# A change to a kernel

A Trainium2 kernel in raw Bass. Each change is traced through the code before it is run; then its result is given, and at the end why.

## The reference

~~~python
import numpy as np
import jax
import jax.numpy as jnp
def _softmax(x, axis=-1):
    return jax.nn.softmax(x, axis=axis)
def _gelu(x):
    return jax.nn.gelu(x, approximate=True)
def _silu(x):
    return jax.nn.silu(x)
def _sigmoid(x):
    return jax.nn.sigmoid(x)
def _layernorm(x, axis=-1, eps=1e-05):
    m = jnp.mean(x, axis=axis, keepdims=True)
    v = jnp.var(x, axis=axis, keepdims=True)
    return (x - m) / jnp.sqrt(v + eps)
def _scatter_add(tgt, idx, src, axis=0):
    return tgt.at[idx].add(src)
def _segment_sum(src, seg, n):
    return jax.ops.segment_sum(src, seg, n)
kernel_name = 'mk_gnn_resnorm_d2_gnn_r64_f6167a'
def setup_inputs(seed: int=0):
    np.random.seed(seed)
    _w = jnp.asarray
    def _rec_inputs():
        import jax
        import jax.numpy as jnp
        _gk = jax.random.key(seed)
        x = -0.000202 + 1 * jax.random.normal(jax.random.fold_in(_gk, 1), (50000, 128), jnp.float32)
        _s = jax.random.randint(jax.random.fold_in(_gk, 2), (6250,), 0, 50000, jnp.int32)
        _d = jax.random.randint(jax.random.fold_in(_gk, 3), (6250,), 0, 50000, jnp.int32)
        _loop = jnp.arange(50000, dtype=jnp.int32)
        src = jnp.concatenate([_s, _d, _loop])
        dst = jnp.concatenate([_d, _s, _loop])
        _o = jnp.argsort(dst, stable=True)
        src = src[_o]
        dst = dst[_o]
        return (x, src, dst)
    x, src, dst = _rec_inputs()
    def _L0_gnn_setup():
        import jax, jax.numpy as jnp
        import numpy as np
        N_NODES = 50000
        N_EDGES = 9375
        D = 128
        def _graphconv(h, src_idx, dst_idx, W, b, n_nodes):
            ones = jnp.ones_like(src_idx, dtype=h.dtype)
            deg_out = jax.ops.segment_sum(ones, src_idx, num_segments=n_nodes)
            deg_in = jax.ops.segment_sum(ones, dst_idx, num_segments=n_nodes)
            norm_src = jax.lax.rsqrt(jnp.maximum(deg_out, 1.0))
            norm_dst = jax.lax.rsqrt(jnp.maximum(deg_in, 1.0))
            hs = h * norm_src[:, None]
            msgs = hs[src_idx]
            agg = jax.ops.segment_sum(msgs, dst_idx, num_segments=n_nodes)
            return agg * norm_dst[:, None] @ W + b
        key = jax.random.key(seed)
        ks = jax.random.split(key, 6)
        x = jax.random.normal(ks[0], (N_NODES, D), dtype=jnp.float32)
        src_idx = jax.random.randint(ks[1], (N_EDGES,), 0, N_NODES, dtype=jnp.int64)
        dst_idx = jax.random.randint(ks[2], (N_EDGES,), 0, N_NODES, dtype=jnp.int64)
        W1 = jax.random.normal(ks[3], (D, D), dtype=jnp.float32) * (1.0 / np.sqrt(D))
        b1 = jnp.zeros((D,), dtype=jnp.float32)
        W2 = jax.random.normal(ks[4], (D, D), dtype=jnp.float32) * (1.0 / np.sqrt(D))
        b2 = jnp.zeros((D,), dtype=jnp.float32)
        return {'x': x, 'src_idx': src_idx, 'dst_idx': dst_idx, 'W1': W1, 'b1': b1, 'W2': W2, 'b2': b2}
    _L0_gnn_all = _L0_gnn_setup()
    _L0_gnn_in = {k: v for k, v in _L0_gnn_all.items() if k in ('W1', 'b1', 'W2', 'b2')}
    del _L0_gnn_all
    def _L1_gnn_setup():
        import jax, jax.numpy as jnp
        import numpy as np
        N_NODES = 50000
        N_EDGES = 12500
        D = 128
        def _mlp(h, W1, b1, W2, b2):
            return jax.nn.relu(h @ W1 + b1) @ W2 + b2
        key = jax.random.key(seed)
        ks = jax.random.split(key, 6)
        s = 0.05
        x = jax.random.normal(ks[0], (N_NODES, D), dtype=jnp.float32)
        edge_index = jax.random.randint(ks[1], (2, N_EDGES), 0, N_NODES, dtype=jnp.int64)
        We1 = jax.random.normal(ks[2], (2 * D, D), dtype=jnp.float32) * s
        be1 = jnp.zeros((D,), dtype=jnp.float32)
        We2 = jax.random.normal(ks[3], (D, D), dtype=jnp.float32) * s
        be2 = jnp.zeros((D,), dtype=jnp.float32)
        Wn1 = jax.random.normal(ks[4], (2 * D, D), dtype=jnp.float32) * s
        bn1 = jnp.zeros((D,), dtype=jnp.float32)
        Wn2 = jax.random.normal(ks[5], (D, D), dtype=jnp.float32) * s
        bn2 = jnp.zeros((D,), dtype=jnp.float32)
        return {'x': x, 'edge_index': edge_index, 'We1': We1, 'be1': be1, 'We2': We2, 'be2': be2, 'Wn1': Wn1, 'bn1': bn1, 'Wn2': Wn2, 'bn2': bn2}
    _L1_gnn_all = _L1_gnn_setup()
    _L1_gnn_in = {k: v for k, v in _L1_gnn_all.items() if k in ('We1', 'be1', 'We2', 'be2', 'Wn1', 'bn1', 'Wn2', 'bn2')}
    del _L1_gnn_all
    return {'x': x, 'src': src, 'dst': dst, 'L0_gnn_W1': _L0_gnn_in['W1'], 'L0_gnn_b1': _L0_gnn_in['b1'], 'L0_gnn_W2': _L0_gnn_in['W2'], 'L0_gnn_b2': _L0_gnn_in['b2'], 'L1_gnn_We1': _L1_gnn_in['We1'], 'L1_gnn_be1': _L1_gnn_in['be1'], 'L1_gnn_We2': _L1_gnn_in['We2'], 'L1_gnn_be2': _L1_gnn_in['be2'], 'L1_gnn_Wn1': _L1_gnn_in['Wn1'], 'L1_gnn_bn1': _L1_gnn_in['bn1'], 'L1_gnn_Wn2': _L1_gnn_in['Wn2'], 'L1_gnn_bn2': _L1_gnn_in['bn2']}
def reference(x, src, dst, L0_gnn_W1, L0_gnn_b1, L0_gnn_W2, L0_gnn_b2, L1_gnn_We1, L1_gnn_be1, L1_gnn_We2, L1_gnn_be2, L1_gnn_Wn1, L1_gnn_bn1, L1_gnn_Wn2, L1_gnn_bn2):
    import jax
    import jax.numpy as jnp
    def _L0_gnn_ref(x, src_idx, dst_idx, W1, b1, W2, b2):
        import jax, jax.numpy as jnp
        import numpy as np
        N_NODES = 50000
        N_EDGES = 9375
        D = 128
        def _graphconv(h, src_idx, dst_idx, W, b, n_nodes):
            ones = jnp.ones_like(src_idx, dtype=h.dtype)
            deg_out = jax.ops.segment_sum(ones, src_idx, num_segments=n_nodes)
            deg_in = jax.ops.segment_sum(ones, dst_idx, num_segments=n_nodes)
            norm_src = jax.lax.rsqrt(jnp.maximum(deg_out, 1.0))
            norm_dst = jax.lax.rsqrt(jnp.maximum(deg_in, 1.0))
            hs = h * norm_src[:, None]
            msgs = hs[src_idx]
            agg = jax.ops.segment_sum(msgs, dst_idx, num_segments=n_nodes)
            return agg * norm_dst[:, None] @ W + b
        n = x.shape[0]
        h = jax.nn.relu(_graphconv(x, src_idx, dst_idx, W1, b1, n))
        h = jax.nn.relu(_graphconv(h, src_idx, dst_idx, W2, b2, n))
        return h
    def _L1_gnn_ref(x, edge_index, We1, be1, We2, be2, Wn1, bn1, Wn2, bn2):
        import jax, jax.numpy as jnp
        import numpy as np
        N_NODES = 50000
        N_EDGES = 12500
        D = 128
        def _mlp(h, W1, b1, W2, b2):
            return jax.nn.relu(h @ W1 + b1) @ W2 + b2
        src = edge_index[0]
        dst = edge_index[1]
        e_in = jnp.concatenate([x[src], x[dst]], axis=-1)
        edge_new = _mlp(e_in, We1, be1, We2, be2)
        agg = jax.ops.segment_sum(edge_new, dst, num_segments=x.shape[0])
        mesh_new = _mlp(jnp.concatenate([x, agg], axis=-1), Wn1, bn1, Wn2, bn2)
        return x + mesh_new
    edge_index = jnp.stack([src, dst])
    x = _layernorm(x + _L0_gnn_ref(x, src, dst, L0_gnn_W1, L0_gnn_b1, L0_gnn_W2, L0_gnn_b2), axis=-1)
    x = _layernorm(x + _L1_gnn_ref(x, edge_index, L1_gnn_We1, L1_gnn_be1, L1_gnn_We2, L1_gnn_be2, L1_gnn_Wn1, L1_gnn_bn1, L1_gnn_Wn2, L1_gnn_bn2), axis=-1)
    return x
_drawn_inputs = setup_inputs
def setup_inputs(seed=0):
    import zlib
    import numpy as np
    out = dict(_drawn_inputs(seed))
    spreads = {'L0_gnn_b1': (0.0, 0.1),
     'L0_gnn_b2': (0.0, 0.1),
     'L1_gnn_be1': (0.0, 0.8),
     'L1_gnn_be2': (0.0, 0.54),
     'L1_gnn_bn1': (0.0, 0.433),
     'L1_gnn_bn2': (0.0, 0.1)}
    factors = {}
    for name, (base, spread) in spreads.items():
        noise = np.random.default_rng([zlib.crc32(name.encode()), seed]).standard_normal(out[name].shape)
        drawn = base * np.exp(spread * noise) if base else spread * noise
        out[name] = jnp.asarray(drawn.astype(out[name].dtype))
    for name, factor in factors.items():
        out[name] = (out[name] * factor).astype(out[name].dtype)
    return out
~~~

## The kernel

This version passes the check below. Parts that the changes do not touch are left out, as marked.

~~~python
from contextlib import ExitStack
import concourse.bass as bass
from concourse import mybir
F32 = mybir.dt.float32
BF16 = mybir.dt.bfloat16
I32 = mybir.dt.int32
F16 = mybir.dt.float16
ALU = mybir.AluOpType
ACT = mybir.ActivationFunctionType
P = 128
EPS = 1e-5
def gnn(nc, x, src, dst, W1, b1, W2, b2, We1, be1, We2, be2, Wn1, bn1, Wn2, bn2, out):
    N, D = x.shape
    E = src.shape[0]
    EP = 125
    ET = E // EP
    assert EP * ET == E and D == P
    B = 4
    GN = B * P
    G = -(-N // GN)
    NP = G * GN
    LASTP = (N - (G - 1) * GN) // B
    assert LASTP * B == N - (G - 1) * GN and G % 2 == 0
    TRASH = N
    with ExitStack() as ctx:
        def sb(name, shape, dt=F32):
            return ctx.enter_context(nc.sbuf_tensor(name, shape, dt))
        def ps(name, shape, dt=F32):
            return ctx.enter_context(nc.psum_tensor(name, shape, dt))
        def own(name):
            return ctx.enter_context(nc.semaphore(name))
        def table(name, cols=D):
            return nc.dram_tensor(name, [NP, cols], F32, kind="Internal").ap()
        agg_tab = [table("agg1_tab"), table("agg2_tab"), table("relu_tab")]
        hs_tab = table("hs_tab")
        x1_tab = table("x1_tab")
        norm_tab = nc.dram_tensor("norm_tab", [P * G * B, 1], F32, kind="Internal").ap()
        deg_tab = nc.dram_tensor("deg_tab", [G * B, P], F32, kind="Internal").ap()
        src_i = sb("src_i", [EP, ET], I32)
        dst_i = sb("dst_i", [EP, ET], I32)
        nidx_i = sb("nidx_i", [EP, ET], I32)
        code = [sb(f"code{k}", [EP, ET]) for k in range(4)]
        tmp_i = [sb(f"tmp_i{k}", [EP, ET], I32) for k in range(2)]
        dst_f = sb("dst_f", [EP, ET])
        iota_c = sb("iota_c", [P, G * B], F16)
        iota_p = sb("iota_p", [P, 1])
        trash = sb("trash", [P, 1])
        ident = sb("ident", [P, P])
# ... lines 49 to 54 left out
        nsrc = sb("nsrc", [P, G * B])
        ndst = sb("ndst", [P, G * B])
        rt = sb("rt", [P, G * B])
        degT = sb("degT", [P, 4, P])
        zero = sb("zero", [P, 3584])
        w1 = sb("w1", [P, D]); w2 = sb("w2", [P, D])
        we1a = sb("we1a", [P, D]); we1b = sb("we1b", [P, D]); we2 = sb("we2", [P, D])
        wn1a = sb("wn1a", [P, D]); wn1b = sb("wn1b", [P, D]); wn2 = sb("wn2", [P, D])
# ... lines 63 to 65 left out
        vrow = sb("vrow", [1, D])
        b1b = sb("b1b", [P, D]); b2b = sb("b2b", [P, D]); be1b = sb("be1b", [P, D]); bn2b = sb("bn2b", [P, D])
        col = sb("col", [EP, 4], I32)
        rows = sb("rows", [EP, 2, D])
        nrow = sb("nrow", [EP, 1])
        dstB = sb("dstB", [EP, EP])
        same = sb("same", [EP, EP])
        junk = sb("junk", [EP, EP])
        cnt = sb("cnt", [EP, 4])
        scat_i = sb("scat_i", [EP, 1], I32)
        msg = sb("msg", [EP, D])
        comb = sb("comb", [EP, D])
        edT = sb("edT", [P, 2, EP])
        ga = [sb(f"ga{k}", [P, B, D]) for k in range(2)]
        gx = [sb(f"gx{k}", [P, B, D]) for k in range(2)]
        gd = [sb(f"gd{k}", [1, GN]) for k in range(2)]
        aT = [sb(f"aT{k}", [P, GN]) for k in range(2)]
        xT = [sb(f"xT{k}", [P, GN]) for k in range(2)]
        mT = [sb(f"mT{k}", [P, GN]) for k in range(2)]
        y = [sb(f"y{k}", [P, B, D]) for k in range(2)]
        z = [sb(f"z{k}", [P, B, D]) for k in range(2)]
        go = [sb(f"go{k}", [P, B, D]) for k in range(2)]
        st = sb("st", [P, B, 6]); mv = sb("mv", [P, B, 2]); sd = sb("sd", [P, B]); rs = sb("rs", [P, B])
        eps = sb("eps", [P, 1])
        pA = [ps(f"pA{k}", [P, 512]) for k in range(2)]
# ... lines 91 to 96 left out
        def sem(name):
            return ctx_sem.enter_context(nc.semaphore(name))
# ... lines 99 to 112 left out
        stored = [[sem(f"stored{s}{k}") for k in range(2)] for s in range(3)]
        ctx_sem.close()
        def tiles(eng, body):
            body(0)
            with eng.Fori(1, ET) as t:
                body(t)
        def wait(eng, semaphore, value):
            if not (isinstance(value, int) and value <= 0):
                eng.wait_ge(semaphore, value)
# ... lines 122 to 129 left out
        def rows_of(t, g):
            return t.rearrange("(g p i) d -> g p i d", p=P, i=B)[bass.ds(g, 1)].rearrange("g p i d -> (g p) i d")
        SLOTS = P
        HN = GN // 2
        T = 2 * G
        WIN = HN + SLOTS
        CS = 100
        CW = WIN + CS
        CL = (E - CW) // CS + 1
        KEY = 1 << 16
        win_tab = [nc.dram_tensor(f"win_tab{k}", [CL + 1, CW], I32, kind="Internal").ap() for k in range(2)]
        vpart_tab = nc.dram_tensor("vpart_tab", [6, D], BF16, kind="Internal").ap()
        deg16_tab = nc.dram_tensor("deg16_tab", [G * B, P], BF16, kind="Internal").ap()
# ... lines 143 to 151 left out
        first_win = sb("first_win", [P, 2])
        first_i = sb("first_i", [P, 2], I32)
        my_first = sb("my_first", [P, 2])
        win_i = [sb(f"win_i{k}", [P, 2, CW], I32) for k in range(2)]
        win_f = [sb(f"win_f{k}", [P, 2, CW]) for k in range(2)]
        wa = sb("wa", [P, 2, CW])
        wb = sb("wb", [P, 2, CW])
        keys = sb("keys", [P, 2, SLOTS])
        kT = sb("kT", [P, 2, G], I32)
        t0 = sb("t0", [P, 2, G], I32); t1 = sb("t1", [P, 2, G], I32); t2 = sb("t2", [P, 2, G], I32)
        sidx = sb("sidx", [P, 2, G], I32)
        didx = sb("didx", [P, 2, G], I32)
        nidx = sb("nidx", [P, 2, G], I32)
        dcode = sb("dcode", [P, 2, G])
        srow = sb("srow", [P, 2, G]); scol = sb("scol", [P, 2, G])
        dq = sb("dq", [P, 2, G], BF16)
        di = sb("di", [P, 2, G], BF16)
        iota_b = sb("iota_b", [P, HN], BF16)
        hp = zero[:, 0:G * 32].bitcast(BF16).rearrange("p (g q) -> p g q", g=G)
        hi = sb("hi", [P, G, B], BF16)
        degT16 = sb("degT16", [P, 4, P], BF16)
        wes = sb("wes", [P, D])
# ... lines 174 to 176 left out
        vres = sb("vres", [1, 2, D])
        vp3 = sb("vp3", [3, 2, D], BF16)
        fcol = [sb(f"fcol{r}", [P, 4], I32) for r in range(4)]
        fx = [sb(f"fx{r}", [P, B, D]) for r in range(4)]
        fx2 = [sb(f"fx2{r}", [P, B, D]) for r in range(4)]
        fr = [sb(f"fr{r}", [P, 4, D]) for r in range(4)]
        fn = [sb(f"fn{r}", [P, 2]) for r in range(4)]
        fd = [sb(f"fd{r}", [3, GN], BF16) for r in range(4)]
        fhot = [sb(f"fhot{r}", [P, 2, HN]) for r in range(2)]
        fy = [sb(f"fy{r}", [P, B, D]) for r in range(4)]
        fe = [sb(f"fe{r}", [P, GN]) for r in range(2)]
        fs = [sb(f"fs{r}", [P, GN]) for r in range(2)]
        fm = [sb(f"fm{r}", [P, 2, D]) for r in range(2)]
        fst = [sb(f"fst{r}", [P, B, 6]) for r in range(4)]
        fmv = [sb(f"fmv{r}", [P, B, 2]) for r in range(4)]
        fsd = [sb(f"fsd{r}", [P, B]) for r in range(4)]
        frs = [sb(f"frs{r}", [P, B]) for r in range(4)]
# ... lines 194 to 197 left out
        keys_set = own("keys_set"); keys_turned = own("keys_turned"); slots_set = own("slots_set")
        f_hot = own("f_hot"); f_hist = own("f_hist"); f_hp = own("f_hp"); f_in = own("f_in"); f_recip = own("f_recip"); f_norm = own("f_norm")
        f_degt = own("f_degt"); f_deg16 = own("f_deg16"); f_tabs = own("f_tabs"); f_fuse_pe = own("f_fuse_pe"); f_fuse = own("f_fuse"); f_parts = own("f_parts"); f_parts_in = own("f_parts_in")
        f_clean = own("f_clean")
        class Phase:
            def __init__(self, s):
                def four(name):
                    return [own(f"{name}_{s}_{r}") for r in range(4)]
                self.x_in = four("rows_of_group")
                self.x2_in = four("x_of_group") if s == 1 else None
                self.d_in = four("degrees_of_group") if s == 2 else None
                self.gathered = four("gathered")
                self.stored = [own(f"stored_{s}_{r}") for r in range(2)]
                self.col_set = own(f"col_set_{s}")
                self.hot_set = own(f"hot_set_{s}")
                self.summed = own(f"summed_{s}")
                self.evacuated = own(f"evacuated_{s}")
                self.mixed = own(f"mixed_{s}")
                self.scaled = own(f"scaled_{s}")
                self.rsum = own(f"rsum_{s}")
                self.radd = own(f"radd_{s}")
                self.hid = own(f"hid_{s}")
                self.hidact = own(f"hidact_{s}")
                self.outp = own(f"outp_{s}")
                self.posted = own(f"posted_{s}")
                self.rooted = own(f"rooted_{s}")
                self.recip = own(f"recip_{s}")
                self.inverted = own(f"inverted_{s}")
                self.result = own(f"result_{s}")
        phases = [Phase(s) for s in range(3)]
        LOADS = 2 + 8 + 2 + 4 + 2
        class At:
            def __init__(self, g, r, u):
                self.g, self.r, self.u = g, r, u
                self.b = r % 2
                self.half = 2 * u + r // 2
        def pipeline(eng, body, lead, lag):
            def fixed(j):
                def at(d):
                    g = j + d
                    return At(g, g % 4, g // 4) if 0 <= g < G else None
                return at
            def turning(i, jm):
                def at(d):
                    k = jm + d
                    return At(4 * i + k, k % 4, i + k // 4)
                return at
            for j in range(-lead, 4):
                body(fixed(j))
            with eng.Fori(1, G // 4) as i:
                for jm in range(4):
                    body(turning(i, jm))
            for j in range(4 * (G // 4), G + lag):
                body(fixed(j))
        def after(eng, semaphore, at, back=0):
            wait(eng, semaphore, at.g + (1 - back))
        def landed(eng, semaphore, at, dmas=1, back=0):
            wait(eng, semaphore[at.r], at.u * (16 * dmas) + 16 * dmas * (1 - back))
        def tables_complete(eng, s):
            for b in range(2):
                eng.wait_ge(phases[s].stored[b], 16 * (G // 2))
        def slow_sync(sp):
            sp.wait_ge(zero_set, 1)
            nz = 0
# ... lines 262 to 328 left out
            def hots(b, t, u):
                wait(dve, hist_done, u)
                for k in range(2):
                    nc.vector.tensor_scalar(hot[b][0:EP, k, :], iota_c[0:EP, 0:P], code[2 * k][:, bass.ds(t, 1)], None, ALU.is_equal)
                    last = nc.vector.tensor_scalar(hotc[b][0:EP, k, :], iota_c[0:EP, :], code[2 * k + 1][:, bass.ds(t, 1)], None, ALU.is_equal)
                last.then_inc(hot_ready, 1)
# ... lines 335 to 390 left out
                def bc(v, g):
                    return v[:, bass.ds(g * B, B)].rearrange("p (i o) -> p i o", o=1).to_broadcast([P, B, D])
                def bd(v):
                    return v[:, :].rearrange("p (o d) -> p o d", o=1).to_broadcast([P, B, D])
# ... lines 395 to 398 left out
                    def link(ins):
                        c[0] += 1
                        ins.then_inc(chain, 1)
                        dve.wait_ge(chain, g * per + (base + c[0]))
                    def v3(t):
                        return t.rearrange("p (i d) -> p i d", i=B)
# ... lines 405 to 542 left out
        def fast_sync(sp):
# ... lines 544 to 553 left out
            for s in range(3):
                ph = phases[s]
                if s:
                    tables_complete(sp, s - 1)
                if s == 2:
                    sp.wait_ge(f_tabs, 16 * 5)
                lag = (3, 3, 4)[s]
                def body(at, s=s, ph=ph, lag=lag):
                    g = at(0)
                    if g:
                        if s == 0:
                            after(sp, ph.hot_set, g, 4)
                        else:
                            after(sp, ph.posted, g, 4)
                            after(sp, ph.hid if s == 2 else ph.summed, g, 4)
                        sp.sem_inc(held, 1)
                        last = isinstance(g.g, int) and g.g == G - 1
                        for t, tab, arrived in ((fx, (x, hs_tab, x1_tab)[s], ph.x_in), (fx2, x, ph.x2_in)):
                            if t is fx2 and s != 1:
                                continue
                            if tab is x and last:
                                sp.dma_start(t[g.r][0:LASTP, :, :], x[(G - 1) * GN:N, :].rearrange("(p i) d -> p i d", i=B)).then_inc(arrived[g.r], 16)
                            else:
                                sp.dma_start(t[g.r][:, :, :], tab[bass.ds(g.g * GN, GN), :].rearrange("(p i) d -> p i d", i=B)).then_inc(arrived[g.r], 16)
                        if s == 2:
                            sp.dma_start(fd[g.r][:, :], deg16_tab.rearrange("(g i) p -> g (i p)", i=B)[bass.ds(g.g, 1), :].to_broadcast([3, GN])).then_inc(ph.d_in[g.r], 16)
                    g = at(-lag)
                    if g:
                        after(sp, ph.result, g)
                        sp.sem_inc(held, 1)
                        if s < 2:
                            sp.dma_start((hs_tab, x1_tab)[s][bass.ds(g.g * GN, GN), :].rearrange("(p i) d -> p i d", i=B), go[g.b][:, :, :]).then_inc(ph.stored[g.b], 16)
                        elif isinstance(g.g, int) and g.g == G - 1:
                            sp.dma_start(out[(G - 1) * GN:N, :].rearrange("(p i) d -> p i d", i=B), go[g.b][0:LASTP, :, :]).then_inc(ph.stored[g.b], 16)
                        else:
                            sp.dma_start(out[bass.ds(g.g * GN, GN), :].rearrange("(p i) d -> p i d", i=B), go[g.b][:, :, :]).then_inc(ph.stored[g.b], 16)
                pipeline(sp, body, 0, lag)
            tables_complete(sp, 2)
        def fast_pool(pool):
            for r in range(4):
                nc.gpsimd.memset(fr[r][:, :, :], 0.0).then_inc(f_clean, 1)
                nc.gpsimd.memset(fn[r][:, :], 0.0).then_inc(f_clean, 1)
            pool.wait_ge(f_clean, 8)
            pool.wait_ge(slots_set, 1)
            pool.wait_ge(f_tabs, 16 * 5)
            for s in range(3):
                ph = phases[s]
                if s:
                    tables_complete(pool, s - 1)
                n_rows = 2 if s == 1 else 4
                def body(at, s=s, ph=ph, n_rows=n_rows):
                    g = at(1)
                    if g:
                        landed(pool, ph.gathered, g, n_rows, 1)
                        last = nc.gpsimd.tensor_copy(fcol[g.r][:, 0:2], sidx[:, :, bass.ds(g.g, 1)].rearrange("p h o -> p (h o)"))
                        if s != 1:
                            last = nc.gpsimd.tensor_copy(fcol[g.r][:, 2:4], (nidx, None, didx)[s][:, :, bass.ds(g.g, 1)].rearrange("p h o -> p (h o)"))
                        last.then_inc(ph.col_set, 1)
                    g = at(0)
                    if g:
                        after(pool, ph.col_set, g)
                        after(pool, ph.summed, g, 4)
                        if s == 0:
                            after(pool, ph.hot_set, g, 4)
                        pool.sem_inc(held, 1)
                        for k in range(n_rows):
                            if s == 0 and k > 1:
                                dest, tab, bound = fn[g.r][:, k - 2:k - 1], norm_tab, P * G * B - 1
                            else:
                                dest, tab, bound = fr[g.r][:, k, :], (x, hs_tab, x1_tab)[s], N - 1
                            nc.gpsimd.indirect_dma_start(out=dest, out_offset=None, in_=tab[:, :],
                                                         in_offset=bass.IndirectOffsetOnAxis(ap=fcol[g.r][:, k:k + 1], axis=0),
                                                         bounds_check=bound, oob_is_err=False).then_inc(ph.gathered[g.r], 16)
                pipeline(pool, body, 1, 0)
        def fast_vector(dve, n):
            def step(ins):
                n[0] += 1
                ins.then_inc(chain, 1)
                dve.wait_ge(chain, n[0])
# ... lines 633 to 643 left out
            def bits(dest, of, a, b, opa, opb=None):
                step(nc.vector.tensor_scalar(dest[:, :, :], of[:, :, :], a, b, opa, opb) if opb is not None
                     else nc.vector.tensor_scalar(dest[:, :, :], of[:, :, :], a, None, opa))
            SHR, SHL, AND = ALU.logical_shift_right, ALU.logical_shift_left, ALU.bitwise_and
# ... lines 648 to 662 left out
            def hots(t, b, u):
                wait(dve, f_hist, t - 1)
                nc.vector.tensor_scalar(hot[b][:, 0, :], iota_b[:, 0:P], srow[:, :, :].rearrange("p h g -> p (h g)")[:, bass.ds(t, 1)], None, ALU.is_equal)
                nc.vector.tensor_scalar(hotc[b][:, 0, :], iota_c[:, :], scol[:, :, :].rearrange("p h g -> p (h g)")[:, bass.ds(t, 1)], None, ALU.is_equal).then_inc(f_hot, 1)
            hots(0, 0, 0)
            hots(1, 1, 0)
            with dve.Fori(1, T // 2) as i:
                hots(2 * i, 0, i)
                hots(2 * i + 1, 1, i)
            for h in range(2):
                if h:
                    dve.wait_ge(f_in, 1)
                step(nc.vector.tensor_tensor(hp[:, :, :], iota_b[:, 0:64].rearrange("p (o q) -> p o q", o=1).to_broadcast([P, G, 64]),
# ... lines 676 to 701 left out
            dve.wait_ge(f_norm, 2)
            def per_group(v, g):
                return v[:, bass.ds(g.g * B, B)].rearrange("p (i o) -> p i o", o=1).to_broadcast([P, B, D])
            def bias(v):
                return v[:, :].rearrange("p (o d) -> p o d", o=1).to_broadcast([P, B, D])
            def v3(t):
                return t.rearrange("p (i d) -> p i d", i=B)
            for s in range(3):
                ph = phases[s]
                if s:
# ... lines 712 to 714 left out
                def hot_rows(g, s=s, ph=ph):
                    after(dve, ph.summed if s < 2 else ph.rsum, g, 2)
                    if s == 0:
                        dve.wait_ge(ph.x_in[g.r], 16 * g.u + 16)
                        nc.vector.tensor_tensor(y[g.b][:, :, :], fx[g.r][:, :, :], per_group(nsrc, g), ALU.mult)
                        landed(dve, ph.gathered, g, 4)
                    for h in range(2):
                        c = dcode[:, h, bass.ds(g.g, 1)]
                        if s == 0:
                            last = nc.vector.tensor_scalar(fhot[g.b][:, h, :], iota_b[:, :], c, fn[g.r][:, h:h + 1], ALU.is_equal, ALU.mult)
                        else:
                            last = nc.vector.tensor_scalar(fhot[g.b][:, h, :], iota_b[:, :], c, None, ALU.is_equal)
                    last.then_inc(ph.hot_set, 1)
                def link(g, k, ins, per=per, base=base):
                    ins.then_inc(chain, 1)
                    dve.wait_ge(chain, g.g * per + (base + k))
                def post(g, s=s, ph=ph, link=link):
                    if s == 0:
                        after(dve, ph.scaled, g)
                        link(g, 1, nc.vector.tensor_tensor(z[g.b][:, :, :], z[g.b][:, :, :], bias(b1b), ALU.add))
                        wait(dve, ph.stored[g.b], 16 * g.half)
                        nc.vector.scalar_tensor_tensor(go[g.b][:, :, :], z[g.b][:, :, :], 0.0, per_group(nsrc, g), ALU.max, ALU.mult).then_inc(ph.result, 1)
                        return
                    if s == 1:
                        after(dve, ph.scaled, g)
# ... lines 740 to 760 left out
                def body(at, s=s, ph=ph):
                    if s == 2 and at(0):
                        g = at(0)
                        after(dve, ph.rsum, g)
                        after(dve, ph.scaled, g)
                        after(dve, ph.hid, g, 2)
                        nc.vector.tensor_tensor(aT[g.b][:, :], pC[0][:, :], fs[g.b][:, :], ALU.add).then_inc(ph.radd, 1)
                    if at(2):
                        hot_rows(at(2))
                    if at(0 if s < 2 else -1):
                        post(at(0 if s < 2 else -1))
                    if s and at(-1 if s < 2 else -2):
                        invert(at(-1 if s < 2 else -2))
                pipeline(dve, body, 2, (0, 1, 2)[s])
                n[0] += per * G
        def fast_scalar(act):
            act.wait_ge(f_recip, 1)
            nc.scalar.activation(nsrc[:, :], nsrc[:, :], ACT.Sqrt).then_inc(f_norm, 1)
            nc.scalar.activation(ndst[:, :], ndst[:, :], ACT.Sqrt).then_inc(f_norm, 1)
            act.wait_ge(f_norm, 2)
            act.wait_ge(loaded, 16 * LOADS)
            for s in range(3):
                ph = phases[s]
                if s:
                    tables_complete(act, s - 1)
                def normalise(g, ph=ph):
                    after(act, ph.inverted, g)
                    wait(act, ph.stored[g.b], 16 * g.half)
                    for i in range(B):
                        last = nc.scalar.activation(go[g.b][:, i, :], fy[g.r][:, i, :], ACT.Identity,
                                                    scale=frs[g.r][:, i:i + 1], bias=fnm[g.r][:, i:i + 1])
                    last.then_inc(ph.result, 1)
                def root(g, ph=ph):
                    after(act, ph.posted, g)
                    nc.scalar.activation(fsd[g.r][:, :], fmv[g.r][:, :, 1], ACT.Sqrt, bias=eps[:, 0:1]).then_inc(ph.rooted, 1)
                def body(at, s=s, ph=ph, root=root, normalise=normalise):
                    g = at(1)
                    if g:
                        after(act, ph.summed, g)
                        if s < 2:
                            after(act, ph.mixed, g, 2)
                            nc.scalar.copy(aT[g.b][:, :], pA[g.b][:, :]).then_inc(ph.evacuated, 1)
                        else:
                            after(act, ph.hid, g, 2)
# ... lines 805 to 834 left out
                            root(at(-1))
                        if at(-2):
                            normalise(at(-2))
                pipeline(act, body, 1, (0, 2, 3)[s])
        def fast_tensor(pe):
            pe.wait_ge(keys_set, 1)
            for h in range(2):
# ... lines 842 to 870 left out
            def halves(t, h):
                return t[:, :].rearrange("p (i h q) -> p h i q", i=B, h=2)[:, h]
            for s in range(3):
# ... lines 874 to 876 left out
                def sums(dest, rows, g, first):
                    for h in range(2):
                        last = nc.tensor.matmul(halves(dest, h), rows[:, h, :], fhot[g.b][:, h, :].rearrange("p (i q) -> p i q", i=B),
                                                start=first and h == 0, stop=h == 1, skip_group_check=True)
                    return last
                def stage_a(g, s=s, ph=ph, sums=sums):
                    if s < 2:
                        after(pe, ph.hot_set, g)
                        pe.wait_ge(ph.x_in[g.r], 16 * g.u + 16)
                        landed(pe, ph.gathered, g, 4 if s == 0 else 2)
                        after(pe, ph.evacuated, g, 2)
                        for i in range(B):
                            nc.tensor.matmul(pA[g.b][:, i * P:(i + 1) * P], (y[g.b] if s == 0 else fx[g.r])[:, i, :], ident[:, :],
                                             start=i == 0, stop=False, skip_group_check=True)
                        sums(pA[g.b], fr[g.r], g, False).then_inc(ph.summed, 1)
                        return
                    pe.wait_ge(ph.x_in[g.r], 16 * g.u + 16)
                    landed(pe, ph.gathered, g, 4)
# ... lines 895 to 1000 left out
        def _(dve):
            n = [0]
            def step(ins):
                n[0] += 1
                ins.then_inc(chain, 1)
                dve.wait_ge(chain, n[0])
            dve.wait_ge(loaded, 16 * LOADS)
            dve.wait_ge(consts, 7)
            dve.wait_ge(consts, 13)
            for k, v in enumerate((src_i, dst_i)):
# ... lines 1011 to 1084 left out
_INS = ['x', 'src', 'dst', 'L0_gnn_W1', 'L0_gnn_b1', 'L0_gnn_W2', 'L0_gnn_b2', 'L1_gnn_We1', 'L1_gnn_be1', 'L1_gnn_We2',
        'L1_gnn_be2', 'L1_gnn_Wn1', 'L1_gnn_bn1', 'L1_gnn_Wn2', 'L1_gnn_bn2']
def kernel(**inputs):
# ... lines 1088 to 1093 left out
    for name in _INS:
        a = _np.ascontiguousarray(inputs[name])
        arrays[f"in_{name}_dram"] = a
        args.append(nc.dram_tensor(f"in_{name}_dram", a.shape, _mybir.dt.from_np(a.dtype), kind="ExternalInput").ap())
    args.append(nc.dram_tensor("out_0_dram", args[0].shape, F32, kind="ExternalOutput").ap())
# ... lines 1099 to 1102 left out
~~~

## The check

Each version is built for the chip and then run in the instruction-level simulator with its race detector on. The run must end, and the outputs must be finite and agree with the reference within bounds. A version can fail by a data race, a semaphore race, a deadlock, NaN or inf, wrong values, a read of memory that it has not written, or a refusal by the build. The simulator fills memory that was never written with NaN and refuses most reads of bytes that still belong to an earlier tile.

## Change 1, to the kernel above

~~~diff
--- before.py
+++ after.py
@@ -36,12 +36,20 @@
         x1_tab = table("x1_tab")
         norm_tab = nc.dram_tensor("norm_tab", [P * G * B, 1], F32, kind="Internal").ap()
         deg_tab = nc.dram_tensor("deg_tab", [G * B, P], F32, kind="Internal").ap()
+        SLOTS = P
+        early = sb("early", [P, G, 2, D])
+        early_flat = early[:, :, :, :].rearrange("p g h d -> p (g h d)")
+        taken = [0]
+        def within(cols, dt=F32):
+            taken[0] += cols
+            part = early_flat[:, taken[0] - cols:taken[0]]
+            return part if dt == F32 else part.bitcast(dt)
         src_i = sb("src_i", [EP, ET], I32)
         dst_i = sb("dst_i", [EP, ET], I32)
-        nidx_i = sb("nidx_i", [EP, ET], I32)
+        nidx_i = within(ET, I32)[0:EP, :]
         code = [sb(f"code{k}", [EP, ET]) for k in range(4)]
-        tmp_i = [sb(f"tmp_i{k}", [EP, ET], I32) for k in range(2)]
-        dst_f = sb("dst_f", [EP, ET])
+        tmp_i = [within(ET, I32)[0:EP, :] for k in range(2)]
+        dst_f = within(ET)[0:EP, :]
         iota_c = sb("iota_c", [P, G * B], F16)
         iota_p = sb("iota_p", [P, 1])
         trash = sb("trash", [P, 1])
@@ -56,7 +64,7 @@
         ndst = sb("ndst", [P, G * B])
         rt = sb("rt", [P, G * B])
         degT = sb("degT", [P, 4, P])
-        zero = sb("zero", [P, 3584])
+        zero = within(3584)
         w1 = sb("w1", [P, D]); w2 = sb("w2", [P, D])
         we1a = sb("we1a", [P, D]); we1b = sb("we1b", [P, D]); we2 = sb("we2", [P, D])
         wn1a = sb("wn1a", [P, D]); wn1b = sb("wn1b", [P, D]); wn2 = sb("wn2", [P, D])
@@ -66,23 +74,23 @@
         vrow = sb("vrow", [1, D])
         b1b = sb("b1b", [P, D]); b2b = sb("b2b", [P, D]); be1b = sb("be1b", [P, D]); bn2b = sb("bn2b", [P, D])
         col = sb("col", [EP, 4], I32)
-        rows = sb("rows", [EP, 2, D])
+        rows = within(2 * D)[0:EP, :].rearrange("p (k d) -> p k d", k=2)
         nrow = sb("nrow", [EP, 1])
-        dstB = sb("dstB", [EP, EP])
-        same = sb("same", [EP, EP])
-        junk = sb("junk", [EP, EP])
+        dstB = within(EP)[0:EP, :]
+        same = within(EP)[0:EP, :]
+        junk = within(EP)[0:EP, :]
         cnt = sb("cnt", [EP, 4])
         scat_i = sb("scat_i", [EP, 1], I32)
-        msg = sb("msg", [EP, D])
-        comb = sb("comb", [EP, D])
-        edT = sb("edT", [P, 2, EP])
+        msg = within(D)[0:EP, :]
+        comb = within(D)[0:EP, :]
+        edT = within(2 * EP).rearrange("p (k e) -> p k e", k=2)
         ga = [sb(f"ga{k}", [P, B, D]) for k in range(2)]
         gx = [sb(f"gx{k}", [P, B, D]) for k in range(2)]
-        gd = [sb(f"gd{k}", [1, GN]) for k in range(2)]
+        gd = [within(GN)[0:1, :] for k in range(2)]
         aT = [sb(f"aT{k}", [P, GN]) for k in range(2)]
         xT = [sb(f"xT{k}", [P, GN]) for k in range(2)]
         mT = [sb(f"mT{k}", [P, GN]) for k in range(2)]
-        y = [sb(f"y{k}", [P, B, D]) for k in range(2)]
+        y = [within(B * D).rearrange("p (i d) -> p i d", i=B) for k in range(2)]
         z = [sb(f"z{k}", [P, B, D]) for k in range(2)]
         go = [sb(f"go{k}", [P, B, D]) for k in range(2)]
         st = sb("st", [P, B, 6]); mv = sb("mv", [P, B, 2]); sd = sb("sd", [P, B]); rs = sb("rs", [P, B])
@@ -152,10 +160,13 @@
         first_win = sb("first_win", [P, 2])
         first_i = sb("first_i", [P, 2], I32)
         my_first = sb("my_first", [P, 2])
-        win_i = [sb(f"win_i{k}", [P, 2, CW], I32) for k in range(2)]
-        win_f = [sb(f"win_f{k}", [P, 2, CW]) for k in range(2)]
-        wa = sb("wa", [P, 2, CW])
-        wb = sb("wb", [P, 2, CW])
+        taken[0] = 0
+        def halved(t):
+            return t.rearrange("p (h w) -> p h w", h=2)
+        win_i = [halved(within(2 * CW, I32)) for k in range(2)]
+        win_f = [halved(within(2 * CW)) for k in range(2)]
+        wa, wb = halved(within(2 * CW)), halved(within(2 * CW))
+        taken[0] = 0
         keys = sb("keys", [P, 2, SLOTS])
         kT = sb("kT", [P, 2, G], I32)
         t0 = sb("t0", [P, 2, G], I32); t1 = sb("t1", [P, 2, G], I32); t2 = sb("t2", [P, 2, G], I32)
@@ -167,7 +178,10 @@
         dq = sb("dq", [P, 2, G], BF16)
         di = sb("di", [P, 2, G], BF16)
         iota_b = sb("iota_b", [P, HN], BF16)
-        hp = zero[:, 0:G * 32].bitcast(BF16).rearrange("p (g q) -> p g q", g=G)
+        late = sb("late", [P, 7, GN])
+        hp = late[:, :, :].rearrange("p k n -> p (k n)")[:, 0:G * 32].bitcast(BF16).rearrange("p (g q) -> p g q", g=G)
+        def rows4(k):
+            return late[:, k, :].rearrange("p (i d) -> p i d", i=B)
         hi = sb("hi", [P, G, B], BF16)
         degT16 = sb("degT16", [P, 4, P], BF16)
         wes = sb("wes", [P, D])
@@ -177,16 +191,17 @@
         vres = sb("vres", [1, 2, D])
         vp3 = sb("vp3", [3, 2, D], BF16)
         fcol = [sb(f"fcol{r}", [P, 4], I32) for r in range(4)]
-        fx = [sb(f"fx{r}", [P, B, D]) for r in range(4)]
-        fx2 = [sb(f"fx2{r}", [P, B, D]) for r in range(4)]
-        fr = [sb(f"fr{r}", [P, 4, D]) for r in range(4)]
+        fx = gx + [rows4(0), rows4(1)]
+        fx2 = [within(B * D).rearrange("p (i d) -> p i d", i=B) for r in range(4)]
+        fr = ga + [rows4(2), rows4(3)]
         fn = [sb(f"fn{r}", [P, 2]) for r in range(4)]
         fd = [sb(f"fd{r}", [3, GN], BF16) for r in range(4)]
-        fhot = [sb(f"fhot{r}", [P, 2, HN]) for r in range(2)]
-        fy = [sb(f"fy{r}", [P, B, D]) for r in range(4)]
-        fe = [sb(f"fe{r}", [P, GN]) for r in range(2)]
-        fs = [sb(f"fs{r}", [P, GN]) for r in range(2)]
+        fhot = [sb("fhot0", [P, 2, HN]), late[:, 6, :].rearrange("p (h n) -> p h n", h=2)]
+        fy = [within(B * D).rearrange("p (i d) -> p i d", i=B) for r in range(4)]
+        fe = [within(GN) for r in range(2)]
+        fs = [within(GN) for r in range(2)]
         fm = [sb(f"fm{r}", [P, 2, D]) for r in range(2)]
+        fo = go + [rows4(4), rows4(5)]
         fst = [sb(f"fst{r}", [P, B, 6]) for r in range(4)]
         fmv = [sb(f"fmv{r}", [P, B, 2]) for r in range(4)]
         fsd = [sb(f"fsd{r}", [P, B]) for r in range(4)]
@@ -198,7 +213,7 @@
         keys_set = own("keys_set"); keys_turned = own("keys_turned"); slots_set = own("slots_set")
         f_hot = own("f_hot"); f_hist = own("f_hist"); f_hp = own("f_hp"); f_in = own("f_in"); f_recip = own("f_recip"); f_norm = own("f_norm")
         f_degt = own("f_degt"); f_deg16 = own("f_deg16"); f_tabs = own("f_tabs"); f_fuse_pe = own("f_fuse_pe"); f_fuse = own("f_fuse"); f_parts = own("f_parts"); f_parts_in = own("f_parts_in")
-        f_clean = own("f_clean")
+        f_clean = own("f_clean"); early_in = own("early_in")
         class Phase:
             def __init__(self, s):
                 def four(name):
@@ -207,12 +222,13 @@
                 self.x2_in = four("x_of_group") if s == 1 else None
                 self.d_in = four("degrees_of_group") if s == 2 else None
                 self.gathered = four("gathered")
-                self.stored = [own(f"stored_{s}_{r}") for r in range(2)]
+                self.stored = four("stored")
                 self.col_set = own(f"col_set_{s}")
                 self.hot_set = own(f"hot_set_{s}")
                 self.summed = own(f"summed_{s}")
                 self.evacuated = own(f"evacuated_{s}")
                 self.mixed = own(f"mixed_{s}")
+                self.scaled_msg = own(f"scaled_msg_{s}") if s == 0 else None
                 self.scaled = own(f"scaled_{s}")
                 self.rsum = own(f"rsum_{s}")
                 self.radd = own(f"radd_{s}")
@@ -226,11 +242,12 @@
                 self.result = own(f"result_{s}")
         phases = [Phase(s) for s in range(3)]
         LOADS = 2 + 8 + 2 + 4 + 2
+        def v3(t):
+            return t.rearrange("p (i d) -> p i d", i=B)
         class At:
             def __init__(self, g, r, u):
                 self.g, self.r, self.u = g, r, u
                 self.b = r % 2
-                self.half = 2 * u + r // 2
         def pipeline(eng, body, lead, lag):
             def fixed(j):
                 def at(d):
@@ -254,8 +271,8 @@
         def landed(eng, semaphore, at, dmas=1, back=0):
             wait(eng, semaphore[at.r], at.u * (16 * dmas) + 16 * dmas * (1 - back))
         def tables_complete(eng, s):
-            for b in range(2):
-                eng.wait_ge(phases[s].stored[b], 16 * (G // 2))
+            for r in range(4):
+                eng.wait_ge(phases[s].stored[r], 16 * len(range(r, G, 4)))
         def slow_sync(sp):
             sp.wait_ge(zero_set, 1)
             nz = 0
@@ -557,7 +574,7 @@
                     tables_complete(sp, s - 1)
                 if s == 2:
                     sp.wait_ge(f_tabs, 16 * 5)
-                lag = (3, 3, 4)[s]
+                lag = 4
                 def body(at, s=s, ph=ph, lag=lag):
                     g = at(0)
                     if g:
@@ -582,45 +599,49 @@
                         after(sp, ph.result, g)
                         sp.sem_inc(held, 1)
                         if s < 2:
-                            sp.dma_start((hs_tab, x1_tab)[s][bass.ds(g.g * GN, GN), :].rearrange("(p i) d -> p i d", i=B), go[g.b][:, :, :]).then_inc(ph.stored[g.b], 16)
+                            sp.dma_start((hs_tab, x1_tab)[s][bass.ds(g.g * GN, GN), :].rearrange("(p i) d -> p i d", i=B), fo[g.r][:, :, :]).then_inc(ph.stored[g.r], 16)
                         elif isinstance(g.g, int) and g.g == G - 1:
-                            sp.dma_start(out[(G - 1) * GN:N, :].rearrange("(p i) d -> p i d", i=B), go[g.b][0:LASTP, :, :]).then_inc(ph.stored[g.b], 16)
+                            sp.dma_start(out[(G - 1) * GN:N, :].rearrange("(p i) d -> p i d", i=B), fo[g.r][0:LASTP, :, :]).then_inc(ph.stored[g.r], 16)
                         else:
-                            sp.dma_start(out[bass.ds(g.g * GN, GN), :].rearrange("(p i) d -> p i d", i=B), go[g.b][:, :, :]).then_inc(ph.stored[g.b], 16)
+                            sp.dma_start(out[bass.ds(g.g * GN, GN), :].rearrange("(p i) d -> p i d", i=B), fo[g.r][:, :, :]).then_inc(ph.stored[g.r], 16)
                 pipeline(sp, body, 0, lag)
             tables_complete(sp, 2)
         def fast_pool(pool):
             for r in range(4):
                 nc.gpsimd.memset(fr[r][:, :, :], 0.0).then_inc(f_clean, 1)
                 nc.gpsimd.memset(fn[r][:, :], 0.0).then_inc(f_clean, 1)
-            pool.wait_ge(f_clean, 8)
+            nc.gpsimd.memset(early_flat[:, 12 * CW:], 0.0).then_inc(f_clean, 1)
+            pool.wait_ge(f_clean, 9)
             pool.wait_ge(slots_set, 1)
+            for g in range(G):
+                for h in range(2):
+                    nc.gpsimd.indirect_dma_start(out=early[:, g, h, :], out_offset=None, in_=x[:, :],
+                                                 in_offset=bass.IndirectOffsetOnAxis(ap=sidx[:, h, g:g + 1], axis=0),
+                                                 bounds_check=N - 1, oob_is_err=False).then_inc(early_in, 16)
             pool.wait_ge(f_tabs, 16 * 5)
             for s in range(3):
                 ph = phases[s]
                 if s:
                     tables_complete(pool, s - 1)
-                n_rows = 2 if s == 1 else 4
+                n_rows = 4 if s == 2 else 2
                 def body(at, s=s, ph=ph, n_rows=n_rows):
                     g = at(1)
                     if g:
                         landed(pool, ph.gathered, g, n_rows, 1)
-                        last = nc.gpsimd.tensor_copy(fcol[g.r][:, 0:2], sidx[:, :, bass.ds(g.g, 1)].rearrange("p h o -> p (h o)"))
-                        if s != 1:
-                            last = nc.gpsimd.tensor_copy(fcol[g.r][:, 2:4], (nidx, None, didx)[s][:, :, bass.ds(g.g, 1)].rearrange("p h o -> p (h o)"))
+                        last = nc.gpsimd.tensor_copy(fcol[g.r][:, 0:2], (sidx if s else nidx)[:, :, bass.ds(g.g, 1)].rearrange("p h o -> p (h o)"))
+                        if s == 2:
+                            last = nc.gpsimd.tensor_copy(fcol[g.r][:, 2:4], didx[:, :, bass.ds(g.g, 1)].rearrange("p h o -> p (h o)"))
                         last.then_inc(ph.col_set, 1)
                     g = at(0)
                     if g:
                         after(pool, ph.col_set, g)
                         after(pool, ph.summed, g, 4)
-                        if s == 0:
-                            after(pool, ph.hot_set, g, 4)
                         pool.sem_inc(held, 1)
                         for k in range(n_rows):
-                            if s == 0 and k > 1:
-                                dest, tab, bound = fn[g.r][:, k - 2:k - 1], norm_tab, P * G * B - 1
+                            if s == 0:
+                                dest, tab, bound = fn[g.r][:, k:k + 1], norm_tab, P * G * B - 1
                             else:
-                                dest, tab, bound = fr[g.r][:, k, :], (x, hs_tab, x1_tab)[s], N - 1
+                                dest, tab, bound = fr[g.r][:, k, :], (None, hs_tab, x1_tab)[s], N - 1
                             nc.gpsimd.indirect_dma_start(out=dest, out_offset=None, in_=tab[:, :],
                                                          in_offset=bass.IndirectOffsetOnAxis(ap=fcol[g.r][:, k:k + 1], axis=0),
                                                          bounds_check=bound, oob_is_err=False).then_inc(ph.gathered[g.r], 16)
@@ -669,6 +690,7 @@
             with dve.Fori(1, T // 2) as i:
                 hots(2 * i, 0, i)
                 hots(2 * i + 1, 1, i)
+            dve.wait_ge(f_clean, 9)
             for h in range(2):
                 if h:
                     dve.wait_ge(f_in, 1)
@@ -704,8 +726,6 @@
                 return v[:, bass.ds(g.g * B, B)].rearrange("p (i o) -> p i o", o=1).to_broadcast([P, B, D])
             def bias(v):
                 return v[:, :].rearrange("p (o d) -> p o d", o=1).to_broadcast([P, B, D])
-            def v3(t):
-                return t.rearrange("p (i d) -> p i d", i=B)
             for s in range(3):
                 ph = phases[s]
                 if s:
@@ -716,14 +736,10 @@
                     after(dve, ph.summed if s < 2 else ph.rsum, g, 2)
                     if s == 0:
                         dve.wait_ge(ph.x_in[g.r], 16 * g.u + 16)
-                        nc.vector.tensor_tensor(y[g.b][:, :, :], fx[g.r][:, :, :], per_group(nsrc, g), ALU.mult)
-                        landed(dve, ph.gathered, g, 4)
+                        nc.vector.tensor_tensor(v3(mT[g.b][:, :]), fx[g.r][:, :, :], per_group(nsrc, g), ALU.mult)
                     for h in range(2):
                         c = dcode[:, h, bass.ds(g.g, 1)]
-                        if s == 0:
-                            last = nc.vector.tensor_scalar(fhot[g.b][:, h, :], iota_b[:, :], c, fn[g.r][:, h:h + 1], ALU.is_equal, ALU.mult)
-                        else:
-                            last = nc.vector.tensor_scalar(fhot[g.b][:, h, :], iota_b[:, :], c, None, ALU.is_equal)
+                        last = nc.vector.tensor_scalar(fhot[g.b][:, h, :], iota_b[:, :], c, None, ALU.is_equal)
                     last.then_inc(ph.hot_set, 1)
                 def link(g, k, ins, per=per, base=base):
                     ins.then_inc(chain, 1)
@@ -732,8 +748,8 @@
                     if s == 0:
                         after(dve, ph.scaled, g)
                         link(g, 1, nc.vector.tensor_tensor(z[g.b][:, :, :], z[g.b][:, :, :], bias(b1b), ALU.add))
-                        wait(dve, ph.stored[g.b], 16 * g.half)
-                        nc.vector.scalar_tensor_tensor(go[g.b][:, :, :], z[g.b][:, :, :], 0.0, per_group(nsrc, g), ALU.max, ALU.mult).then_inc(ph.result, 1)
+                        wait(dve, ph.stored[g.r], 16 * g.u)
+                        nc.vector.scalar_tensor_tensor(fo[g.r][:, :, :], z[g.b][:, :, :], 0.0, per_group(nsrc, g), ALU.max, ALU.mult).then_inc(ph.result, 1)
                         return
                     if s == 1:
                         after(dve, ph.scaled, g)
@@ -779,21 +795,30 @@
             nc.scalar.activation(ndst[:, :], ndst[:, :], ACT.Sqrt).then_inc(f_norm, 1)
             act.wait_ge(f_norm, 2)
             act.wait_ge(loaded, 16 * LOADS)
+            act.wait_ge(early_in, 16 * T)
             for s in range(3):
                 ph = phases[s]
                 if s:
                     tables_complete(act, s - 1)
                 def normalise(g, ph=ph):
                     after(act, ph.inverted, g)
-                    wait(act, ph.stored[g.b], 16 * g.half)
+                    wait(act, ph.stored[g.r], 16 * g.u)
                     for i in range(B):
-                        last = nc.scalar.activation(go[g.b][:, i, :], fy[g.r][:, i, :], ACT.Identity,
+                        last = nc.scalar.activation(fo[g.r][:, i, :], fy[g.r][:, i, :], ACT.Identity,
                                                     scale=frs[g.r][:, i:i + 1], bias=fnm[g.r][:, i:i + 1])
                     last.then_inc(ph.result, 1)
                 def root(g, ph=ph):
                     after(act, ph.posted, g)
                     nc.scalar.activation(fsd[g.r][:, :], fmv[g.r][:, :, 1], ACT.Sqrt, bias=eps[:, 0:1]).then_inc(ph.rooted, 1)
                 def body(at, s=s, ph=ph, root=root, normalise=normalise):
+                    g = at(2)
+                    if s == 0 and g:
+                        landed(act, ph.gathered, g, 2)
+                        after(act, ph.summed, g, 2)
+                        for h in range(2):
+                            last = nc.scalar.activation(fm[g.b][:, h, :], early[:, bass.ds(g.g, 1), h, :].rearrange("p o d -> p (o d)"),
+                                                        ACT.Identity, scale=fn[g.r][:, h:h + 1])
+                        last.then_inc(ph.scaled_msg, 1)
                     g = at(1)
                     if g:
                         after(act, ph.summed, g)
@@ -835,7 +860,7 @@
                             root(at(-1))
                         if at(-2):
                             normalise(at(-2))
-                pipeline(act, body, 1, (0, 2, 3)[s])
+                pipeline(act, body, 2, (0, 2, 3)[s])
         def fast_tensor(pe):
             pe.wait_ge(keys_set, 1)
             for h in range(2):
@@ -883,12 +908,15 @@
                     if s < 2:
                         after(pe, ph.hot_set, g)
                         pe.wait_ge(ph.x_in[g.r], 16 * g.u + 16)
-                        landed(pe, ph.gathered, g, 4 if s == 0 else 2)
+                        if s == 0:
+                            after(pe, ph.scaled_msg, g)
+                        else:
+                            landed(pe, ph.gathered, g, 2)
                         after(pe, ph.evacuated, g, 2)
                         for i in range(B):
-                            nc.tensor.matmul(pA[g.b][:, i * P:(i + 1) * P], (y[g.b] if s == 0 else fx[g.r])[:, i, :], ident[:, :],
-                                             start=i == 0, stop=False, skip_group_check=True)
-                        sums(pA[g.b], fr[g.r], g, False).then_inc(ph.summed, 1)
+                            nc.tensor.matmul(pA[g.b][:, i * P:(i + 1) * P], (v3(mT[g.b][:, :]) if s == 0 else fx[g.r])[:, i, :], ident[:, :],
+                                             start=i == 0, stop=False, is_transpose=True, skip_group_check=True)
+                        sums(pA[g.b], fr[g.r] if s else fm[g.b], g, False).then_inc(ph.summed, 1)
                         return
                     pe.wait_ge(ph.x_in[g.r], 16 * g.u + 16)
                     landed(pe, ph.gathered, g, 4)
@@ -1004,6 +1032,7 @@
                 n[0] += 1
                 ins.then_inc(chain, 1)
                 dve.wait_ge(chain, n[0])
+            step(nc.vector.memset(early_flat[96:P, 0:12 * CW], 0.0))
             dve.wait_ge(loaded, 16 * LOADS)
             dve.wait_ge(consts, 7)
             dve.wait_ge(consts, 13)
~~~

### Trace

1. The diff, in order.
   - `early` [P, G, 2, D] is added, and `within` carves `nidx_i`, `tmp_i`, `dst_f`, `zero`, `rows`, `dstB`, `same`, `junk`, `msg`, `comb`, `edT`, `gd`, `y` from it.
   - `taken` resets. `win_i`, `win_f`, `wa`, `wb` are carved, then after another reset `fx2`, `fy`, `fe`, `fs`.
   - `late` [P, 7, GN] holds `hp`, `fx[2:4]`, `fr[2:4]`, `fo[2:4]`, `fhot[1]`. `fx`/`fr`/`fo` reuse `gx`/`ga`/`go`.
   - `stored` has four slots, `half` goes, and `scaled_msg`, `early_in` and a ninth `f_clean` appear.
   - Sync uses lag 4 and stores from `fo`. Pool gathers x for all groups into `early`; phase 0 then gathers only `fn`.
   - DVE scales x into `mT` with a plain one-hot. ACT scales messages into `fm` with lead 2. PE waits on `scaled_msg` and uses `is_transpose=True`.
   - DVE first memsets `early_flat[96:P, 0:12*CW]`.

2. Sizes. N=50000 gives G=98, T=196, LASTP=84, ET=500, CW=484. `early` has 98·256 = 25088 columns. The first carve ends at 2000+3584+256+375+256+250+1024+1024 = 8769. The window carve ends at 4·968+1936 = 5808 = `12*CW`. The third ends at 2048+2048+1024+1024 = 6144. All are inside. `hp` needs 98·32 = 3136 of 3584 columns in `late`.

3. Space. Added: 100352+14336 = 114688 bytes per partition. Removed: 8769+5808+10752 columns, 101316 bytes. Net growth is 13372 bytes. The printed remainder is about 80 KB, so with `late` and `early` about 195 KB, against about 208 KiB usable. Some allocations are left out, so the total cannot be formed; the printed part fits.

4. Does anything read never-written bytes of `early`? Indices out of bounds are skipped, so empty slots keep old bytes. Columns from 5808 up are zeroed by `nc.gpsimd.memset(early_flat[:, 12 * CW:], 0.0)`, and pool waits `f_clean` 9 before the gathers. Columns below 5808 hold window data, one row per group on up to 98 partitions, and the new DVE memset covers partitions 96 to 127. The leftovers are indices or window floats, and such a slot meets a one-hot that is zero, so finite leftovers give 0. The lines that fill `wa`/`wb` are left out.

5. Can the DVE memset race with another writer of the same bytes? It covers `tmp_i`, `dst_f` and `zero` on partitions 96 up. DVE issues it first and `step` waits for it. Which engine clears `zero`, and whether inside the slow branch, is in left-out lines; `slow_sync` is the only printed waiter on `zero_set`, and no printed fast line touches `zero` now. No collision is shown.

6. Can gathers overwrite windows still in use? `pool.wait_ge(slots_set, 1)` precedes them, and the old code read `sidx` behind the same wait. Slots come from the windows, so those reads are over by then.

7. `early_in`: 196 gathers of +16 make 3136, and `act.wait_ge(early_in, 16 * T)` wants exactly 3136. Only the full sum is awaited, which is how the Trainium skill's page on DMA says completion must be read. No partial wait exists.

8. `hp` in `late`. Pool memsets `fr[2]` and `fr[3]` (rows 2, 3), and DVE writes `hp` over them; `dve.wait_ge(f_clean, 9)` orders that. Does `hp` spoil the zeros of `fr`? Phase 0 no longer reads `fr`; in phase 1 a skipped row meets a zero one-hot, so the product is 0.

9. Sync loads g=2 and g=3 of phase 0 into rows 0 and 1 with no printed wait, since `hot_set` back 4 is ≤ 0. Can that hit `hp` while PE reads it? The 10 lines opening `fast_sync` are left out. `f_tabs` counts five table writes; `norm_tab` can be written only after `f_norm`, which follows `f_recip` and so the degree sums from `hp`. If those stores sit there, the loads come after. The printed lines show no race. `fhot[1]` (row 6) is written by DVE after `dve.wait_ge(f_norm, 2)`.

10. Phase 0 semaphores. Gathers are 2 per group: pool and ACT both use 32 per turn, and ACT for g=4 waits 64 on slot 0. `fn[g.r]` is rewritten after `summed` of g−4, which follows `scaled_msg` of g−4, so dropping the `hot_set` wait leaves it ordered. `fm[g.b]` is rewritten after `summed` g−2. `mT[g.b]` likewise, by the first line of `hot_rows`.

11. Loops for ACT, lead 2: j=−2 gives g=0; at i=23, jm=3 `at(2)` is 97; j=96 gives None. In `turning`, k=5 yields r=1, u=i+1, correct. Every group is scaled once.

12. Deadlock? ACT step j waits `summed` of j for `scaled_msg` j+2. PE `stage_a` j needs `scaled_msg` j (step j−2) and `evacuated` j−2 (step j−3). DVE step j needs `summed` j and `x_in` j+2. Sync step j+2 stands behind the store of j−3, whose result DVE made at step j−3. No cycle.

13. Stores with lag 4: sync loads g before storing g−4, which needs only groups already loaded. DVE and ACT wait `stored[g.r]` for 16·u, the store of g−4 in the same `fo` slot. Totals per slot: 25, 25, 24, 24, matching `len(range(r, G, 4))`. The tail range(96, 102) stores up to 97. Printed uses of `half` are all replaced.

14. `fx2`, `fy`, `fe`, `fs` overwrite `early` columns 0 to 6143, groups 0 to 23. Printed users are phases 1 and 2, behind `tables_complete`, and the phase 0 stores follow every `scaled_msg` read through `summed`. Any use of `y` or of `fe` in unseen lines cannot be judged.

15. `is_transpose=True`: fp32 data, fp32 `pA`, out = in.T @ identity. Only i=0 starts, clearing the bank's bits; i=1 to 3 find clear bits and overwrite. Does `sums` with `start=False` then add? The Trainium skill's page on PSUM says an fp32 transpose did set the bit on its outputs (a bf16 one did not), so it adds. Values equal the earlier identity product.

16. Arithmetic: message x·`fn` in fm, times a 0/1 one-hot, equals the old x times scaled one-hot. ACT `Identity` with a [P,1] scale is a form already used by `normalise`.

17. Weighing: no printed fault. The riskiest access is the load of `fx[2]` over `hp`, closed only by table stores in unseen lines; next is the mixed transpose and accumulation, closed by the fp32 bit rule. The forecast is a pass, with remaining doubt on a data race among the aliased buffers.

Verdict before the run: it passes the check (chance of passing: 75 in 100).

### Result

The version passed the check.

## Why change 1 passed

A near version produced NaN or inf:

~~~text
NonfiniteError: early has 3840 nan elements, 23.4375%
~~~

From that version to this one:

~~~diff
--- before.py
+++ after.py
@@ -1033,4 +1033,5 @@
                 ins.then_inc(chain, 1)
                 dve.wait_ge(chain, n[0])
+            step(nc.vector.memset(early_flat[96:P, 0:12 * CW], 0.0))
             dve.wait_ge(loaded, 16 * LOADS)
             dve.wait_ge(consts, 7)
~~~

The weak place is the empty slots of `early`. The gathers use `bounds_check=N - 1, oob_is_err=False`, so a slot with an out-of-range index is skipped and keeps its old bytes. ACT nevertheless reads all 128 partitions of `early[:, bass.ds(g.g, 1), h, :]`.

From column `12 * CW` = 5808 up, the Pool memset clears the bytes. Below that lie the window buffers. The message counts 3840 NaN elements, 23.4375% of 16384 = 128·128, so it describes one [P, D] block. 3840 / 128 = 30 whole rows, which is 128 − G with G = 98: likely partitions 98 to 127, which the window stage never writes. The message names neither instruction nor partitions; the reader is likely the `ACT.Identity` activation.

The only differing line, `step(nc.vector.memset(early_flat[96:P, 0:12 * CW], 0.0))`, writes those rows. It begins at 96, so two window partitions are cleared too, before the windows fill them. `step` makes DVE wait for it, and the gathers come later, behind `slots_set`.

The deciding rule comes from the check: memory never written holds NaN. The message reports that NaN in `early` itself, and by arithmetic a zero one-hot would not cancel it. Finite leftovers times zero give 0. The kernel before the change gathered into `fr`, which Pool had zeroed whole. What stale bytes a chip would hold there: not run.

The trace in hindsight. The forecast was right. Step 4 decided it: it named the skipped slots, the 98 window partitions, the memset over 96 to 127, and the split at column 5808, which matches the 30 NaN rows of the near run. Steps 4, 5, 8, 9, 14 and part of 3 rested on left-out lines: the writers of `wa`, `wb` and `zero`, the values in `hp`, the opening of `fast_sync`, other uses of `y` and `fe`, and unseen allocations. The pass settles for the checker that these aliases do not race on the paths this run executed, that the space suffices, and that the fp32 transposes followed by accumulation give right sums. It settles neither the races nor the sums for the chip.

To carry over. When a gather that skips out-of-range indices is pointed at memory reused from another stage, check that every partition and column the later full-height read covers was written before, including partitions beyond those the earlier stage used.
